# A change to a kernel

A Trainium2 kernel in raw Bass. Each change is traced through the code before it is run; then its result is given, and at the end why.

## The inputs

From the reference program:

~~~python
kernel_name = 'mk_decoder_postln_d1_seqx_r8_d43e91'
~~~

The reference program's inputs, by name, type and shape:

~~~text
x: float32 [8, 128, 256]
ctx_2048: float32 [8, 128, 256]
L0_attn_W: float32 [512, 256]
L0_attn_b: float32 [512]
L0_xattn_time_decay: float32 [256]
L0_xattn_time_first: float32 [256]
L0_ffn_W_up: float32 [1024, 256]
L0_ffn_b_up: float32 [1024]
L0_ffn_W_down: float32 [128, 1024]
L0_ffn_b_down: float32 [128]
L0_ffn_W_q: float32 [1024, 128]
L0_ffn_keys: float32 [8, 45, 2, 64]
L0_ffn_down_embed: float32 [2048, 128]
L0_ffn_up_embed: float32 [2048, 256]
~~~

## The kernel

This version passes the check below. Parts that the changes do not touch are left out, as marked.

~~~python
from contextlib import ExitStack
import concourse.bass as bass
from concourse import mybir
F32 = mybir.dt.float32
BF16 = mybir.dt.bfloat16
I32 = mybir.dt.int32
U32 = mybir.dt.uint32
ALU = mybir.AluOpType
ACT = mybir.ActivationFunctionType
AX_X = mybir.AxisListType.X
P = 128
def decoder_kernel(nc, xT_in, ctxT_in, attn_WT, attn_b, time_decay, time_first, W_upT, b_up, W_downT, b_down,
                   W_q, keys_T, down_embed_T, up_embed, out, a_scratch):
    D, TOK = xT_in.shape
    T = out.shape[1]
    KC = D // P
    PAR = 2
    GT = PAR * T
    GROUPS = TOK // GT
# ... lines 20 to 24 left out
    HEADS = QC
    HALVES = 2
    K8 = 8
    SLOTS = HEADS * K8
    NB = 16
    NROW = P
    BANKP = 16
    NBANK = T // BANKP
    NQ = 4
    QP = T // NQ
    TILES = P // (PAR * NB)
    QUADS = BANKP // TILES
    EPS = 1e-5
    NEG = -1e38
    half_rows = (slice(0, SLOTS), slice(SLOTS, 2 * SLOTS))
    assert 2 * SLOTS == P and PAR * NB * BANKP == 512 and D == 256
    with ExitStack() as ctx:
        def sb(name, shape, dt):
            return ctx.enter_context(nc.sbuf_tensor(name, shape, dt))
        def sem(name):
            return ctx.enter_context(nc.semaphore(name))
# ... lines 46 to 92 left out
        NS = PAR * SLOTS
# ... lines 94 to 96 left out
        pick = scr[:, 4 * W:6 * W].bitcast(BF16).rearrange("p (x i s) -> p x i s", i=K8, s=SLOTS)
        index = scr[:, 2 * W:4 * W].bitcast(BF16).rearrange("p (x i s) -> p x i s", i=K8, s=SLOTS)
        sc = sb("sc", [P, PAR, HEADS, K8], F32)
        pk = sb("pk", [P, PAR, HEADS, K8], U32)
        rank = sb("rank", [P, PAR, HALVES, SLOTS], BF16)
        pij = scr[:, 0:2 * NS].bitcast(U32).rearrange("p (r x s) -> p r x s", r=PAR, x=HALVES)
        ixy = scr[:, 2 * NS:4 * NS].rearrange("p (r x s) -> p r x s", r=PAR, x=HALVES)
        flat = sb("flat", [P, NS], I32)
        ab_i = sb("ab_i", [P, 2, NS], I32)
        bp = sb("bp", [P, 2, NS], F32)
        a16 = sb("a16", [P, NS], BF16)
        esc = sb("esc", [P, PAR * HEADS, K8], F32)
        esum = sb("esum", [P, PAR * HEADS], F32)
        bT = sb("bT", [P, T], BF16)
        pT = sb("pT", [P, T], F32)
        oh_row = sb("oh_row", [P, T, P], BF16)
        at_setup = oh_row[:, :, :].rearrange("p t s -> p (t s)").bitcast(F32)
        wq = at_setup[:, 0:QC * P].rearrange("p (c d) -> p c d", c=QC)
        keys = at_setup[:, QC * P:QC * P + PH * HH * NK].rearrange("p (c k) -> p c k", c=PH)
# ... lines 116 to 127 stand in the diff
        wcol = sb("wcol", [P, 2, 3, PAR * NB, QP], BF16)
        stats = sb("stats", [P, PAR, 6], F32)
# ... lines 130 to 143 stand in the diff
        s_ctx_first = sem("ctx_of_first_group_loaded")
        s_x = sem("x_loaded")
# ... lines 146 to 154 left out
        s_zeros = sem("zeros_ready")
# ... lines 156 to 161 left out
        s_mix_step = sem("mixer_vector_step")
# ... lines 163 to 190 left out
        s_abp = sem("slots_ready")
# ... lines 192 to 194 left out
        s_ib = [sem(f"rows_broadcast_quarter{n}") for n in range(NQ)]
        s_ohr = sem("onehot_row_ready")
        s_ohrT = [sem(f"onehots_turned_quarter{n}") for n in range(NQ)]
        s_z = sem("z_ready")
        s_zpart = [sem(f"z_part{part}_stored") for part in range(3)]
# ... lines 200 to 205 stand in the diff
        s_gsum = sem("gathered_summed")
        s_m = sem("expert_input_ready")
# ... lines 208 to 216 left out
        s_ob = sem("out_normed")
        s_store = sem("out_stored")
        BASE, DMA_BASE = 1, 16
        primed = (s_keep, s_y, s_slotT, s_abpT, s_zpart[2], s_g, s_a, s_ast, s_out, s_ob)
        def first_group(g):
            return isinstance(g, int) and g == 0
        def load_inputs(eng, g, s_x, s_ctx):
            cols = bass.ds(g * GT, GT)
            eng.dma_start(xT[:, :, :], xT_in.rearrange("(k p) t -> p k t", p=P)[:, :, cols]).then_inc(s_x, 16)
            eng.dma_start(vT[:, :, :], ctxT_in.rearrange("(k p) t -> p k t", p=P)[:, :, cols]).then_inc(s_ctx, 16)
        block = ctx.enter_context(nc.Block())
        @block.sync
        def _(sp):
            load_inputs(sp, 0, s_x_first, s_ctx_first)
            sp.dma_start(wa[:, :, :], attn_WT.rearrange("(k p) d -> p k d", p=P)).then_inc(s_w_attn, 16)
            sp.dma_start(wup[:, :, :], W_upT.rearrange("(k p) d -> p k d", p=P)).then_inc(s_w_up, 16)
# ... lines 233 to 239 stand in the diff
            sp.dma_start(ue[:, :, :].rearrange("p b d -> p (b d)"),
                         up_embed.rearrange("(a b) d -> a (b d)", b=NB)).then_inc(s_w_up_embed, 16)
            def rows(g):
                sp.wait_ge(s_abp, g + 1)
                sp.dma_start(a_scratch[bass.ds(g, 1), :, :].rearrange("o t s -> t (o s)"), a16[:, :]).then_inc(s_scr, 16)
                sp.wait_ge(s_a, g * NBANK + BASE)
                sp.wait_ge(s_scr, g * 16 + 16)
                for n in range(NQ):
                    pairs = slice(n * QP, (n + 1) * QP)
                    sp.dma_start(oh_row[:, pairs, :].rearrange("p t s -> p (t s)"),
                                 a_scratch[bass.ds(g, 1), pairs, :].rearrange("o t s -> o (t s)").broadcast_to([P, QP * P])
                                 ).then_inc(s_ib[n], 16)
            def turn_rows(g, n):
# ... lines 253 to 259 stand in the diff
            def store(g):
                sp.wait_ge(s_ob, g * PAR + PAR + BASE)
                sp.dma_start(out.rearrange("(g r) t d -> g t r d", r=PAR)[bass.ds(g, 1)].rearrange("o t r d -> (o t) r d"),
                             ob[:, :, :]).then_inc(s_store, 16)
            def one_round(experts, mixers, ahead):
                turn_rows(experts, 2)
                turn_rows(experts, 3)
                rows(mixers)
# ... lines 268 to 270 left out
            rows(0)
# ... lines 272 to 278 left out
            sp.wait_ge(s_store, 16 * GROUPS + DMA_BASE)
        @block.gpsimd
        def _(pool):
            for s in primed:
                pool.sem_inc(s, BASE)
# ... lines 284 to 288 left out
            nc.gpsimd.memset(aa[:, 0:1], 0.0)
            nc.gpsimd.memset(bb[:, 0:1], 0.0)
# ... lines 291 to 302 stand in the diff
            nc.gpsimd.iota(iota_b[:, :, :], [[1, NB], [0, QP]], base=0, channel_multiplier=0,
                           allow_small_or_imprecise_dtypes=True).then_inc(s_tables, 1)
            nc.gpsimd.memset(wcol[:, :, :, :, :], 0.0).then_inc(s_tables, 1)
            def load(g):
                if first_group(g):
                    return
                pool.wait_ge(s_y, g * 2 + BASE)
                load_inputs(pool, g, s_x, s_ctx)
            def wkv3(g):
                pool.wait_ge(s_ea, g + 1)
                if first_group(g):
                    pool.wait_ge(s_ctx_first, 16)
                else:
                    pool.wait_ge(s_ctx, g * 16)
                nc.gpsimd.tensor_tensor(num, ea[:, W:2 * W], vT[:, :, :].rearrange("p k t -> p (k t)"), ALU.mult)
                pool.wait_ge(s_aa, g + 1)
                nc.gpsimd.tensor_tensor(uk, ea[:, 0:W], aa[:, 0:W], ALU.mult).then_inc(s_num, 1)
                pool.wait_ge(s_num, g * 2 + 1)
                nc.gpsimd.tensor_tensor(num, num, uk, ALU.add).then_inc(s_num, 1)
            def one_round(experts, mixers, ahead):
                if ahead is not None:
                    wkv3(ahead)
                if ahead is not None and ahead + 1 < GROUPS:
# ... lines 326 to 334 left out
        def _(act):
# ... lines 336 to 359 left out
            def mean(g, n):
                act.wait_ge(s_cen, g * 2 + n + 1)
                nc.scalar.activation(warm[:, 0:1], eps[:, 0:1], ACT.Sqrt)
                nc.scalar.activation(sq[:, :, :], (x1, x2)[n][:, :, :], ACT.Square).then_inc(s_sq, 1)
            def var(g, n):
                act.wait_ge(s_var, g * 2 + n + 1)
                nc.scalar.activation(rstd[:, :], ps_ln[:, GT:2 * GT], ACT.Sqrt, bias=eps[:, 0:1]).then_inc(s_rstd, 1)
                if n == 1:
                    nc.scalar.activation(warm[:, 0:1], eps[:, 0:1], ACT.Silu)
# ... lines 369 to 379 left out
            def keep(g):
# ... lines 381 to 383 left out
                nc.scalar.copy(x2keep[:, :, :], x2[:, :, :]).then_inc(s_keep, 1)
            def up(g, j):
                act.wait_ge(s_up, g * (CC // 2) + j + 1)
                for c in (2 * j, 2 * j + 1):
                    ps = ps_ring[j][:, (c % 2) * GT:(c % 2 + 1) * GT]
                    last = nc.scalar.activation(h1[:, c, :], ps, ACT.Silu, bias=bup[:, c:c + 1])
                last.then_inc(s_h1, 1)
            def down(g):
                if first_group(g):
                    act.wait_ge(s_w_down, 32)
                act.wait_ge(s_down, g + 1)
                nc.scalar.activation(hT[:, :], ps_ln[:, 0:GT], ACT.Identity, bias=bdn[:, 0:1]).then_inc(s_h, 1)
            def score_weights():
                act.wait_ge(s_keyq, 1)
                for hf in range(HALVES):
                    last = nc.scalar.copy(score_w[:, hf, :], ps_pair[hf][:, 0:HEADS * NK])
                last.then_inc(s_score_w, 1)
            def indices(g):
                act.wait_ge(s_simused, g * PAR + PAR)
                for r in range(PAR):
                    for hf in range(HALVES):
                        last = nc.scalar.copy(
                            index[:, r * HALVES + hf].rearrange("p i (h k) -> p i h k", h=HEADS),
                            sidx[:, r, hf].rearrange("p h i -> p i h").unsqueeze(3).broadcast_to([P, K8, HEADS, K8]))
                last.then_inc(s_index, 1)
            def z(g, n, part):
# ... lines 410 to 418 stand in the diff
                        z(g, i - part, part)
            def choose2(g):
                act.wait_ge(s_top, g + 1)
                nc.scalar.activation(esc[:, :, :], esc[:, :, :], ACT.Exp).then_inc(s_esc, 1)
            def slots(g):
                act.wait_ge(s_abpT, g + 1 + BASE)
                nc.scalar.copy(bT[:, :], ps_ln[:, 0:T])
                nc.scalar.copy(pT[:, :], ps_ln[:, T:2 * T]).then_inc(s_slotT, 1)
            def weigh(g, half_of):
                c = slice(half_of * T // 2, (half_of + 1) * T // 2)
                act.wait_ge(s_m, g * 2 + half_of + 1)
                nc.scalar.activation(wr[:, 0, c], zs[:, c], ACT.Silu).then_inc(s_tw, 1)
            def spread(g, n):
                act.wait_ge(s_a, g * NBANK + n + 1 + BASE)
                if n == 0:
                    act.wait_ge(s_store, g * 16 + DMA_BASE)
                if n >= 2:
                    act.wait_ge(s_turn, g * NBANK + n - 1)
                nc.scalar.copy(AT[:, n % 2, :], ps_pair[n % 2][:, :]).then_inc(s_at, 1)
            def turned(g, n):
# ... lines 439 to 450 stand in the diff
                for n in range(4):
                    up(mixers, n)
                down(mixers)
                if ahead is not None:
                    attn(ahead)
# ... lines 456 to 462 left out
                if ahead is not None:
                    mean(ahead, 0)
                spread(experts, 7)
                turned(experts, 6)
                if ahead is not None:
                    var(ahead, 0)
# ... lines 469 to 491 left out
            mean(0, 1)
            var(0, 1)
# ... lines 494 to 499 left out
            mean(1, 0)
            indices(0)
            var(1, 0)
# ... lines 503 to 509 left out
                z_step(0, i)
            slots(0)
# ... lines 512 to 517 stand in the diff
            for n in range(1, NBANK):
                spread(GROUPS - 1, n)
                turned(GROUPS - 1, n - 1)
            turned(GROUPS - 1, NBANK - 1)
            out_stats(GROUPS - 1, 0)
            out_stats(GROUPS - 1, 1)
        @block.vector
        def _(dve):
# ... lines 526 to 529 left out
            def stepper(step_sem, per_group):
                count = [0]
                def step(g, ins, before_plain=False):
                    count[0] += 1
                    ins.then_inc(step_sem, 1)
                    dve.wait_ge(step_sem, g * per_group + count[0])
                    if before_plain:
                        carry_wait()
                def restart():
                    assert count[0] in (0, per_group), count[0]
# ... lines 540 to 546 stand in the diff
                return t[:, :, :].rearrange("p k t -> p (k t)")
            def mean(g, n):
                dve.wait_ge(s_mean, g * 2 + n + 1)
                nc.vector.tensor_tensor((x1, x2)[n][:, :, :], y[:, :, :],
                                        ps_ln[:, 0:GT].unsqueeze(1).broadcast_to([P, KC, GT]),
                                        ALU.subtract).then_inc(s_cen, 1)
            def var(g, n):
                d = (x1, x2)[n]
                dve.wait_ge(s_rstd, g * 2 + n + 1)
                (first_step, mix_step)[n](g, nc.vector.reciprocal(rstd[:, :], rstd[:, :]))
                dve.wait_ge(s_cen, g * 2 + n + 1)
                nc.vector.tensor_tensor(d[:, :, :], d[:, :, :], rstd[:, :].unsqueeze(1).broadcast_to([P, KC, GT]),
                                        ALU.mult).then_inc(s_ln, 1)
            def scan(g):
                if first_group(g):
                    dve.wait_ge(s_neg, 1)
                    nc.vector.tensor_scalar(w_neg[:, :], w_neg[:, :], -1.0, None, ALU.mult).then_inc(s_setup, 1)
# ... lines 564 to 566 left out
                first_step(g, nc.vector.tensor_tensor_scan(flat2(y), gates[:, :, :].rearrange("p s t -> p (s t)"),
                                                           values, 0.0, ALU.mult, ALU.add))
                nc.vector.tensor_tensor(y[:, :, :], y[:, :, :], xT[:, :, :], ALU.add).then_inc(s_y, 1)
# ... lines 570 to 592 left out
            def wkv2(g):
# ... lines 594 to 600 left out
                dve.wait_ge(s_keep, g + BASE)
                nc.vector.tensor_tensor_scan(aa[:, 1:W + 1], eb[:, 0:W], kv, 0.0, ALU.mult, ALU.add).then_inc(s_aa, 1)
                wkv_step(g, nc.vector.tensor_tensor_scan(bb[:, 1:W + 1], eb[:, 0:W], eb[:, W:2 * W], 0.0,
                                                         ALU.mult, ALU.add))
            def wkv3(g):
                dve.wait_ge(s_ea, g + 1)
                wkv_step(g, nc.vector.tensor_tensor(den, ea[:, 0:W], bb[:, 0:W], ALU.mult))
                wkv_step(g, nc.vector.tensor_tensor(den, den, ea[:, W:2 * W], ALU.add))
                wkv_step(g, nc.vector.reciprocal(den, den))
                dve.wait_ge(s_num, g * 2 + 2)
                wkv_step(g, nc.vector.tensor_tensor(num, num, den, ALU.mult))
                nc.vector.tensor_tensor(flat2(y), num, k, ALU.add).then_inc(s_y, 1)
            def best(g, r):
                dve.wait_ge(s_sim, g * PAR + r + 1)
                carry_wait()
                for hf in range(HALVES):
                    ps = ps_ring[2 * r + hf]
                    for h in range(HEADS):
                        last = nc.vector.max(sval[:, r, hf, h, :], ps[:, h * NK:(h + 1) * NK])
                mix_step(g, last, True)
                for hf in range(HALVES):
                    ps = ps_ring[2 * r + hf]
                    for h in range(HEADS):
                        last = nc.vector.max_index(sidx[:, r, hf, h, :], sval[:, r, hf, h, :],
                                                   ps[:, h * NK:(h + 1) * NK])
                last.then_inc(s_simused, 1)
# ... lines 627 to 632 stand in the diff
                        sval[:, r, 0].unsqueeze(3).broadcast_to([P, HEADS, K8, K8]),
                        sval[:, r, 1].unsqueeze(2).broadcast_to([P, HEADS, K8, K8]), ALU.add)
                mix_step(g, last, True)
# ... lines 636 to 638 left out
                mix_step(g, last)
            def choose2(g):
# ... lines 641 to 646 left out
                mix_step(g, last)
            def choose3(g):
                pkf = pk[:, :, :, :].rearrange("p r h k -> p r (h k)")
                nc.vector.tensor_scalar(pij[:, :, 0, :], pkf, 3, None, ALU.logical_shift_right)
                mix_step(g, nc.vector.tensor_scalar(pij[:, :, 1, :], pkf, K8 - 1, None, ALU.bitwise_and))
                mix_step(g, nc.vector.tensor_copy(rank[:, :, :, :], pij[:, :, :, :]))
                ranks = rank[:, :, :, :].rearrange("p r x s -> p (r x) s")
                mix_step(g, nc.vector.tensor_tensor(
                    pick, ranks.unsqueeze(2).broadcast_to([P, PAR * HALVES, K8, SLOTS]),
                    rank_id[:, :, :].unsqueeze(1).broadcast_to([P, PAR * HALVES, K8, SLOTS]), ALU.is_equal))
                dve.wait_ge(s_index, g + 1)
                mix_step(g, nc.vector.tensor_tensor(pick, pick, index, ALU.mult))
                mix_step(g, nc.vector.tensor_tensor(pick[:, :, 0:4], pick[:, :, 0:4], pick[:, :, 4:8], ALU.add))
                mix_step(g, nc.vector.tensor_tensor(pick[:, :, 0:2], pick[:, :, 0:2], pick[:, :, 2:4], ALU.add))
                mix_step(g, nc.vector.tensor_tensor(ixy[:, :, :, :].rearrange("p r x s -> p (r x) s"),
                                                    pick[:, :, 0], pick[:, :, 1], ALU.add))
                mix_step(g, nc.vector.scalar_tensor_tensor(flat[:, :].rearrange("p (r s) -> p r s", r=PAR),
                                                           ixy[:, :, 0, :], float(NK), ixy[:, :, 1, :],
                                                           ALU.mult, ALU.add))
            def choose4(g):
                nc.vector.tensor_scalar(ab_i[:, 0, :], flat[:, :], 4, None, ALU.arith_shift_right)
# ... lines 668 to 673 stand in the diff
                mix_step(g, nc.vector.reciprocal(esum[:, :], esum[:, :]))
                nc.vector.tensor_tensor(bp[:, 1, :].rearrange("p (s k) -> p s k", k=K8), esc[:, :, :],
                                        esum[:, :].unsqueeze(2).broadcast_to([P, PAR * HEADS, K8]),
                                        ALU.mult).then_inc(s_abp, 1)
            def col(g):
                dve.wait_ge(s_tables, 2)
                dve.wait_ge(s_slotT, g + 1 + BASE)
                dve.wait_ge(s_a, g * NBANK + BASE)
                for n in range(NQ):
                    last = nc.vector.tensor_tensor(
# ... lines 684 to 709 stand in the diff
                exp_step(g, nc.vector.tensor_copy(w3[:, 0, c], wr[:, 0, c]))
                exp_step(g, nc.vector.tensor_tensor(wr[:, 1, c], wr[:, 0, c], w3[:, 0, c], ALU.subtract))
                exp_step(g, nc.vector.tensor_copy(w3[:, 1, c], wr[:, 1, c]))
                exp_step(g, nc.vector.tensor_tensor(w3[:, 2, c], wr[:, 1, c], w3[:, 1, c], ALU.subtract))
            def wcols(g, n):
                dve.wait_ge(s_a, g * NBANK + max(n - 1, 0) * 2 + BASE)
                c = slice(n * QP, (n + 1) * QP)
                for r, rows in enumerate(half_rows):
                    last = nc.vector.tensor_tensor(
                        wcol[rows, n % 2, :, r * NB:(r + 1) * NB, :],
                        oh_col[rows, :, c].unsqueeze(1).broadcast_to([SLOTS, 3, NB, QP]),
                        w3[rows, :, c].unsqueeze(2).broadcast_to([SLOTS, 3, NB, QP]), ALU.mult)
                last.then_inc(s_wcol, 1)
            def out_stats(g, r):
                dve.wait_ge(s_out, g * PAR + r + 1 + BASE)
                exp_step(g, nc.vector.bn_stats(stats[:, r, :], ps_out[r][:, 0:D]), True)
                nc.vector.bn_aggr(mv[:, r, :], stats[:, r, :]).then_inc(s_vo, 1)
            def out_norm(g, r):
# ... lines 728 to 731 left out
                nc.vector.tensor_scalar(ob[:, r, :], ps_out[r][:, 0:D], mv[:, r, 0:1], vo[:, r:r + 1],
                                        ALU.subtract, ALU.mult).then_inc(s_ob, 1)
            def restart():
                first_restart()
                mix_restart()
# ... lines 737 to 757 stand in the diff
                if ahead is not None:
                    scan(ahead)
                wcols(experts, 3)
                if ahead is not None:
                    mean(ahead, 0)
                choose1(mixers)
                choose2(mixers)
                if ahead is not None:
                    var(ahead, 0)
                choose3(mixers)
                choose4(mixers)
                if ahead is not None:
                    wkv1(ahead)
# ... lines 771 to 781 stand in the diff
                out_norm(experts, 1)
                restart()
            scan(0)
            mean(0, 0)
            var(0, 0)
# ... lines 787 to 789 left out
            wkv3(0)
            mean(0, 1)
            var(0, 1)
# ... lines 793 to 795 left out
            mean(1, 0)
            choose1(0)
            var(1, 0)
            choose2(0)
            choose3(0)
            choose4(0)
            wkv1(1)
# ... lines 803 to 827 stand in the diff
            out_stats(GROUPS - 1, 1)
            out_norm(GROUPS - 1, 0)
            out_norm(GROUPS - 1, 1)
            restart()
        @block.tensor
        def _(pe):
            def mm(out_, lhsT, rhs, start, stop):
                return nc.tensor.matmul(out_, lhsT, rhs, start=start, stop=stop)
            def attn(g):
                if first_group(g):
                    pe.wait_ge(s_w_attn, 16)
# ... lines 839 to 846 stand in the diff
                                  wa[:, k, d * P:(d + 1) * P], xT[:, k, :], k == 0, k == KC - 1)
                    if d % KC == KC - 1:
                        last.then_inc(s_params, 1)
            def mean(g, n):
                if first_group(g):
                    pe.wait_ge(s_const, 1)
                if n == 1:
                    pe.wait_ge(s_slotT, g + BASE)
                pe.wait_ge(s_y, g * 2 + n + 1 + BASE)
                for k in range(KC):
                    last = mm(ps_ln[:, 0:GT], mean_w[:, :], y[:, k, :], k == 0, k == KC - 1)
                last.then_inc(s_mean, 1)
            def var(g, n):
                pe.wait_ge(s_sq, g * 2 + n + 1)
                for k in range(KC):
                    last = mm(ps_ln[:, GT:2 * GT], mean_w[:, :], sq[:, k, :], k == 0, k == KC - 1)
                last.then_inc(s_var, 1)
            def up(g, j):
                if first_group(g):
# ... lines 866 to 873 stand in the diff
                        last = mm(ps_ring[j][:, (c % 2) * GT:(c % 2 + 1) * GT],
                                  wup[:, k, c * P:(c + 1) * P], x2[:, k, :], k == 0, k == KC - 1)
                last.then_inc(s_up, 1)
            def down(g):
                if first_group(g):
                    pe.wait_ge(s_w_down, 32)
                for c in range(CC):
                    if c % 2 == 0:
                        pe.wait_ge(s_h1, g * (CC // 2) + c // 2 + 1)
                    last = mm(ps_ln[:, 0:GT], wdn[:, c, :], h1[:, c, :], c == 0, c == CC - 1)
                last.then_inc(s_down, 1)
            def score_weights():
                pe.wait_ge(s_w_query, 48)
                for c in range(QC):
                    hf, hp = c // (QC // 2), c % (QC // 2)
                    last = mm(ps_pair[hf][:, hp * HH * NK:(hp + 1) * HH * NK], wq[:, c, :], keys[:, c, :], True, True)
                last.then_inc(s_keyq, 1)
            def sim(g, r):
                if first_group(g):
                    pe.wait_ge(s_score_w, 1)
                pe.wait_ge(s_h, g + 1)
                for hf in range(HALVES):
                    last = mm(ps_ring[2 * r + hf][:, 0:HEADS * NK], hT[:, r * T:(r + 1) * T], score_w[:, hf, :],
                              True, True)
                last.then_inc(s_sim, 1)
            def z(g, n):
                if first_group(g):
# ... lines 901 to 904 left out
                if n >= 4:
                    pe.wait_ge(s_zpart[2], g * NBANK + n - 3 + BASE)
                for j in range(2):
                    last = mm(ps_ring[n % 4][:, j * GT:(j + 1) * GT], deT[:, :, 2 * n + j], hT[:, :], j == 0, j == 1)
                last.then_inc(s_z, 1)
# ... lines 910 to 916 stand in the diff
                    z(g, i)
                for part in range(2):
                    if 0 <= i - 1 - part < NBANK:
                        z_rest(g, i - 1 - part, part)
            def slots(g):
                pe.wait_ge(s_abp, g + 1)
                if not (isinstance(g, int) and g == GROUPS - 1):
                    pe.wait_ge(s_ln, g * 2 + 3)
                for i in range(2):
                    last = nc.tensor.transpose(ps_ln[:, i * T:(i + 1) * T], bp[:, i, :], ident[:, :])
                last.then_inc(s_abpT, 1)
            def gather(g, n):
                if n == 0:
                    pe.wait_ge(s_zpart[2], g * NBANK + NBANK + BASE)
# ... lines 931 to 947 stand in the diff
                if n >= 2:
                    pe.wait_ge(s_at, g * NBANK + n - 1)
                for q in range(QUADS):
                    for part in range(3):
                        for j in range(TILES):
                            t = (n * QUADS + q) * TILES + j
                            last = mm(ps_pair[n % 2][j * PAR * NB:(j + 1) * PAR * NB, q * P:(q + 1) * P],
                                      wcol[:, (t // QP) % 2, part, :, t % QP],
                                      oh_rowT[t // QP][:, t % QP, :], part == 0, part == 2)
                last.then_inc(s_a, 1)
            def turn(g, n):
                if n == 0 and not (isinstance(g, int) and g > GROUPS - 3):
                    pe.wait_ge(s_gv, g + 3)
                pe.wait_ge(s_at, g * NBANK + n + 1)
                pe.wait_ge(s_ast, g * NBANK + n + BASE)
                for q in range(QUADS):
                    last = nc.tensor.transpose(ps_turn[:, q * P:(q + 1) * P], AT[:, n % 2, q * P:(q + 1) * P], ident[:, :])
                last.then_inc(s_turn, 1)
            def outp(g, n):
                r, quarter = n // 4, n % 4
                if n == 0 and not (isinstance(g, int) and g > GROUPS - 3):
                    pe.wait_ge(s_gv, g + 3)
                if n == 0:
                    pe.wait_ge(s_ast, g * NBANK + NBANK + BASE)
                    pe.wait_ge(s_keep, g + 1 + BASE)
                    pe.wait_ge(s_ob, g * PAR + BASE)
                    for rr in range(PAR):
                        for k in range(KC):
                            last = nc.tensor.matmul(ps_out[rr][:, k * P:(k + 1) * P], x2keep[:, k, rr * T:(rr + 1) * T],
                                                    ident[:, :], start=k == 0, stop=False, skip_group_check=True)
                    last.then_inc(s_kept_used, 1)
                for b in range(quarter * NB // 4, (quarter + 1) * NB // 4):
                    last = nc.tensor.matmul(ps_out[r][:, 0:D], A[:, r, b, :], ue[:, b, :],
                                            start=False, stop=b == NB - 1, skip_group_check=True)
# ... lines 982 to 993 stand in the diff
                sim(mixers, 0)
                sim(mixers, 1)
                if ahead is not None:
                    attn(ahead)
# ... lines 998 to 1001 left out
                if ahead is not None:
                    mean(ahead, 0)
# ... lines 1004 to 1007 left out
                if ahead is not None:
                    var(ahead, 0)
# ... lines 1010 to 1020 left out
            mean(0, 0)
            var(0, 0)
            mean(0, 1)
            var(0, 1)
# ... lines 1025 to 1031 left out
            mean(1, 0)
            var(1, 0)
            for i in range(10):
                z_step(0, i)
# ... lines 1036 to 1043 stand in the diff
                turn(GROUPS - 1, n - 1)
            turn(GROUPS - 1, NBANK - 1)
            for n in range(8):
                outp(GROUPS - 1, n)
def kernel(x, ctx_2048, L0_attn_W, L0_attn_b, L0_xattn_time_decay, L0_xattn_time_first, L0_ffn_W_up, L0_ffn_b_up,
# ... lines 1049 to 1054 left out
    def cols(a):
        a = np.asarray(a)
        return lay(a.reshape(-1, P).T)
    x, ctx_2048 = np.asarray(x), np.asarray(ctx_2048)
    B, T, D = x.shape
    heads, nk, halves, dk = L0_ffn_keys.shape
    arrays = {
        "xT_in": lay(x.reshape(B * T, D).T),
        "ctxT_in": lay(ctx_2048.reshape(B * T, D).T),
        "attn_WT": lay(np.asarray(L0_attn_W).T),
# ... lines 1065 to 1084 left out
~~~

## The check

Each version is built for the chip and then run in the instruction-level simulator with its race detector on. The run must end, and the outputs must be finite and agree with the reference within bounds. A version can fail by a data race, a semaphore race, a deadlock, NaN or inf, wrong values, a read of memory that it has not written, or a refusal by the build. The simulator fills memory that was never written with NaN and refuses most reads of bytes that still belong to an earlier tile.

## Change 1, to the kernel above

~~~diff
--- before.py
+++ after.py
@@ -116,12 +116,11 @@
         oh_rowT_own = sb("oh_rowT", [P, 2, QP, NROW], BF16)
         oh_rowT = [oh_rowT_own[:, n] for n in range(2)] + [oh_row[:, n * QP:(n + 1) * QP, :] for n in range(2)]
         oh_col = sb("oh_col", [P, NB, T], BF16)
-        Z3 = sb("Z3", [P, 3, NB, GT], BF16)
+        Z3 = sb("Z3", [P, 3, NQ, NB * PAR, QP], BF16)
         neg_ident = sb("neg_ident", [P, P], BF16)
         A_own = sb("A", [P, T, PAR, NB], F32)
         A = A_own[:, :, :, :].rearrange("p t r b -> p r b t")
         AT = sb("AT", [P, 2, QUADS * P], F32)
-        zsel_own = sb("zsel", [P, QP, NB], F32)
         zs = sb("zs", [P, T], F32)
         wr = sb("wr", [P, 2, T], F32)
         w3 = sb("w3", [P, 3, T], BF16)
@@ -130,14 +129,24 @@
         mv = sb("mv", [P, PAR, 2], F32)
         vo = sb("vo", [P, PAR], F32)
         spare = sb("spare", [P, 64], F32)
-        zsel = (zsel_own[:, :, :], AT[:, 1, :].rearrange("p (t b) -> p t b", b=NB))
+        zsel = (q.rearrange("p (q s) -> p q s", s=P), AT[:, 1, :].rearrange("p (q s) -> p q s", s=P))
         ob = AT[:, 0, :].rearrange("p (r d) -> p r d", r=PAR)
-        Z_of = [Z3[:, part].rearrange("p b (r t) -> p t r b", r=PAR) for part in range(3)]
+        Z_in = [Z3[:, part].rearrange("p q c t -> p c q t") for part in range(3)]
+        Z_of = [Z3[:, part] for part in range(3)]
+        b16 = sb("b16", [P, NS], BF16)
+        BLOCK = PAR * NB
+        neg_pick = sb("neg_pick", [P, BLOCK, PAR * NB], BF16)
+        lane = sb("lane", [P, 1], I32)
+        col_id = sb("col_id", [P, 1], F32)
+        b_at = sb("b_at", [P, 2, QUADS, P], BF16)
+        tile_of = sb("tile_of", [P, TILES], F32)
         bank = [ctx.enter_context(nc.psum_tensor(f"bank{i}", [P, 512], F32)) for i in range(8)]
         ps_pair = (bank[2], bank[1])
         ps_out = (bank[0], bank[1])
         ps_ring = (bank[3], bank[4], bank[6], bank[7])
-        ps_gather = (bank[6], bank[7], bank[2], bank[1])
+        ps_gather = (bank[3], bank[6], bank[2], bank[1])
+        ps_table = (bank[4], bank[7])
+        ps_zs = bank[0][:, 0:T]
         ps_ln = bank[5]
         ps_turn = bank[0]
         s_x_first = sem("x_of_first_group_loaded")
@@ -200,6 +209,11 @@
         s_zrest = [sem(f"z_rest{part}_ready") for part in range(2)]
         s_keep = sem("x2_kept")
         s_kept_used = sem("kept_x2_used")
+        s_col = sem("column_onehots_ready")
+        s_pick = sem("token_picks_step")
+        s_lane = sem("lane_in_tile_ready")
+        s_table = sem("columns_spread_over_lanes")
+        s_b_at = sem("lane_columns_stored")
         s_wkv_step = sem("wkv_vector_step")
         s_g = sem("gathered_ready")
         s_gused = sem("gathered_used")
@@ -233,7 +247,7 @@
             sp.dma_start(wdn[:, :, :], W_downT.rearrange("(k p) d -> p k d", p=P)).then_inc(s_w_down, 16)
             sp.dma_start(bdn[:, :], b_down).then_inc(s_w_down, 16)
             sp.dma_start(wq[:, :, :], W_q.rearrange("(c p) d -> p c d", p=P)).then_inc(s_w_query, 16)
-            sp.wait_ge(s_zeros, 3)
+            sp.wait_ge(s_zeros, 5)
             for hh in range(HH):
                 sp.dma_start(keys[hh * DK:(hh + 1) * DK, :, hh * NK:(hh + 1) * NK], keys_T[hh]).then_inc(s_w_query, 16)
             sp.dma_start(deT[:, :, :].rearrange("p a b -> p (a b)"), down_embed_T).then_inc(s_w_down_embed, 16)
@@ -253,7 +267,7 @@
                 if n < 2:
                     sp.wait_ge(s_ohr, g * NQ + n + 1)
                 else:
-                    sp.wait_ge(s_g, g * NQ + NQ + BASE)
+                    sp.wait_ge(s_g, g * NBANK + NBANK + BASE)
                     sp.wait_ge(s_ohrT[n - 2], g * 16 + 16)
                 sp.dma_start_transpose(oh_rowT[n], oh_row[:, n * QP:(n + 1) * QP, :].rearrange("p t s -> p (t s)")
                                        ).then_inc(s_ohrT[n], 16)
@@ -291,12 +305,25 @@
             nc.gpsimd.memset(mean_w[:, :], 1.0 / D).then_inc(s_const, 1)
             nc.gpsimd.memset(ident[:, :], 0.0).then_inc(s_zeros, 1)
             nc.gpsimd.memset(neg_ident[:, :], 0.0).then_inc(s_zeros, 1)
-            pool.wait_ge(s_zeros, 2)
+            nc.gpsimd.memset(tile_of[:, :], 1.0).then_inc(s_zeros, 1)
+            pool.wait_ge(s_zeros, 3)
+            nc.gpsimd.affine_select(out=tile_of[:, :], in_=tile_of[:, :], compare_op=ALU.is_ge, fill=0.0, base=0,
+                                    pattern=[[-PAR * NB, TILES]], channel_multiplier=1).then_inc(s_zeros, 1)
+            pool.wait_ge(s_zeros, 4)
+            nc.gpsimd.affine_select(out=tile_of[:, :], in_=tile_of[:, :], compare_op=ALU.is_ge, fill=0.0,
+                                    base=PAR * NB - 1, pattern=[[PAR * NB, TILES]], channel_multiplier=-1)
+            nc.gpsimd.iota(lane[:, :], [[0, 1]], base=0, channel_multiplier=1)
             nc.gpsimd.affine_select(out=neg_ident[:, :], in_=neg_ident[:, :], compare_op=ALU.not_equal, fill=-1.0,
                                     base=0, pattern=[[-1, P]], channel_multiplier=1)
             nc.gpsimd.affine_select(out=ident[:, :], in_=ident[:, :], compare_op=ALU.not_equal, fill=1.0,
                                     base=0, pattern=[[-1, P]], channel_multiplier=1).then_inc(s_const, 1)
             nc.gpsimd.memset(keys[:, :, :], 0.0).then_inc(s_zeros, 1)
+            nc.gpsimd.memset(neg_pick[:, :, :], 0.0).then_inc(s_pick, 1)
+            for i in range(P // BLOCK):
+                pool.wait_ge(s_pick, i + 1)
+                nc.gpsimd.affine_select(out=neg_pick[:, :, :], in_=neg_pick[:, :, :], compare_op=ALU.not_equal,
+                                        fill=-1.0, base=-i * BLOCK, pattern=[[-1, BLOCK], [0, PAR * NB]],
+                                        channel_multiplier=1).then_inc(s_pick, 1)
             nc.gpsimd.iota(rank_id[:, :, :], [[1, K8], [0, SLOTS]], base=0, channel_multiplier=0,
                            allow_small_or_imprecise_dtypes=True)
             nc.gpsimd.iota(row_id[:, :], [[0, 1]], base=0, channel_multiplier=1, allow_small_or_imprecise_dtypes=True)
@@ -410,9 +437,9 @@
                 ready = (s_z, s_zrest[0], s_zrest[1])[part]
                 act.wait_ge(ready, g * NBANK + n + 1)
                 if n == 0 and part == 0:
-                    act.wait_ge(s_g, g * NQ + BASE)
-                nc.scalar.copy(Z3[:, part, 2 * n:2 * n + 2, :].rearrange("p b t -> p (b t)"),
-                               ps_ring[n % 4][:, :]).then_inc(s_zpart[part], 1)
+                    act.wait_ge(s_g, g * NBANK + BASE)
+                nc.scalar.copy(Z_in[part][:, 4 * n:4 * n + 4],
+                               ps_ring[n % 4][:, :].rearrange("p (c q t) -> p c q t", c=4, t=QP)).then_inc(s_zpart[part], 1)
             def z_step(g, i):
                 for part in range(3):
                     if 0 <= i - part < NBANK:
@@ -439,12 +466,21 @@
                 act.wait_ge(s_turn, g * NBANK + n + 1)
                 nc.scalar.copy(A[:, :, :, n * BANKP:(n + 1) * BANKP].rearrange("p r b t -> p t r b"),
                                ps_turn[:, :].rearrange("p (t r b) -> p t r b", t=BANKP, r=PAR)).then_inc(s_ast, 1)
+            def lane_columns(g, n):
+                act.wait_ge(s_table, g * NBANK + n + 1)
+                if n >= 2:
+                    act.wait_ge(s_gused, g * NBANK + n - 1)
+                nc.scalar.copy(b_at[:, n % 2], ps_table[n % 2][:, :].rearrange("p (q s) -> p q s", s=P)).then_inc(s_b_at, 1)
             def out_stats(g, r):
                 if r == PAR - 1:
                     act.wait_ge(s_vo, g * PAR + PAR)
                     nc.scalar.activation(vo[:, :], mv[:, :, 1], ACT.Sqrt, bias=eps[:, 0:1]).then_inc(s_ro, 1)
             def one_round(experts, mixers, ahead):
+                for n in range(6):
+                    lane_columns(experts, n)
                 mean(mixers, 1)
+                lane_columns(experts, 6)
+                lane_columns(experts, 7)
                 var(mixers, 1)
                 weigh(experts, 0)
                 weigh(experts, 1)
@@ -512,6 +548,8 @@
             wkv1(1)
             for g in range(GROUPS - 1):
                 one_round(g, g + 1, g + 2 if g + 2 < GROUPS else None)
+            for n in range(NBANK):
+                lane_columns(GROUPS - 1, n)
             weigh(GROUPS - 1, 0)
             weigh(GROUPS - 1, 1)
             spread(GROUPS - 1, 0)
@@ -540,7 +578,7 @@
                     count[0] = 0
                 return step, restart
             first_step, first_restart = stepper(s_first_step, 3)
-            mix_step, mix_restart = stepper(s_mix_step, 18)
+            mix_step, mix_restart = stepper(s_mix_step, 17)
             wkv_step, wkv_restart = stepper(s_wkv_step, 6)
             exp_step, exp_restart = stepper(s_exp_step, 11)
             def flat2(t):
@@ -627,6 +665,9 @@
             def choose1(g):
                 if first_group(g):
                     dve.wait_ge(s_tables, 1)
+                    nc.vector.tensor_scalar(lane[:, :], lane[:, :], PAR * NB - 1, None, ALU.bitwise_and).then_inc(s_lane, 1)
+                    dve.wait_ge(s_lane, 1)
+                    nc.vector.tensor_scalar(col_id[:, :], lane[:, :], -1.0, None, ALU.mult)
                 for r in range(PAR):
                     last = nc.vector.tensor_tensor(
                         sums[:, r].rearrange("p h (i j) -> p h i j", i=K8),
@@ -668,6 +709,9 @@
                 mix_step(g, nc.vector.tensor_scalar(ab_i[:, 1, :], flat[:, :], NB - 1, None, ALU.bitwise_and))
                 dve.wait_ge(s_abpT, g + BASE)
                 nc.vector.tensor_copy(a16[:, :], ab_i[:, 0, :])
+                for r in range(PAR):
+                    nc.vector.tensor_scalar(b16[:, r * SLOTS:(r + 1) * SLOTS], ab_i[:, 1, r * SLOTS:(r + 1) * SLOTS],
+                                            float(PAR), float(r), ALU.mult, ALU.add)
                 nc.vector.tensor_copy(bp[:, 0, :], ab_i[:, 1, :])
                 dve.wait_ge(s_esc, g + 1)
                 mix_step(g, nc.vector.tensor_reduce(esum[:, :], esc[:, :, :], AX_X, ALU.add))
@@ -684,26 +728,24 @@
                         oh_col[:, :, n * QP:(n + 1) * QP],
                         bT[:, n * QP:(n + 1) * QP].unsqueeze(1).broadcast_to([P, NB, QP]),
                         iota_b[:, :, :], ALU.is_equal)
-                mix_step(g, last)
+                last.then_inc(s_col, 1)
+                dve.wait_ge(s_col, g + 1)
             def row(g, n):
                 dve.wait_ge(s_ib[n], g * 16 + 16)
                 o = oh_row[:, n * QP:(n + 1) * QP, :]
                 nc.vector.tensor_scalar(o, o, row_id[:, 0:1], None, ALU.is_equal).then_inc(s_ohr, 1)
             def gather(g, n):
-                dve.wait_ge(s_g, g * NQ + n + 1 + BASE)
+                dve.wait_ge(s_g, g * NBANK + n + 1 + BASE)
+                dve.wait_ge(s_b_at, g * NBANK + n + 1)
                 if n >= 2:
-                    dve.wait_ge(s_gsum, g * NQ + n - 1)
-                nc.vector.tensor_tensor(
-                    zsel[n % 2], ps_gather[n][:, :].rearrange("p (t b) -> p t b", b=NB),
-                    oh_col[:, :, n * QP:(n + 1) * QP].rearrange("p b t -> p t b"), ALU.mult).then_inc(s_gused, 1)
-            def gather_sum(g, n):
-                dve.wait_ge(s_gused, g * NQ + n + 1)
-                nc.vector.tensor_reduce(zs[:, n * QP:(n + 1) * QP], zsel[n % 2], AX_X,
-                                        ALU.add).then_inc(s_gsum, 1)
+                    dve.wait_ge(s_gsum, g * NBANK + n - 1)
+                nc.vector.scalar_tensor_tensor(
+                    zsel[n % 2], b_at[:, n % 2], col_id[:, 0:1],
+                    ps_gather[n % 4][:, :].rearrange("p (q s) -> p q s", s=P), ALU.is_equal, ALU.mult).then_inc(s_gused, 1)
             def weigh1(g, half_of):
                 c = slice(half_of * T // 2, (half_of + 1) * T // 2)
-                dve.wait_ge(s_gsum, g * NQ + half_of * 2 + 2)
-                nc.vector.tensor_tensor(zs[:, c], zs[:, c], pT[:, c], ALU.mult).then_inc(s_m, 1)
+                dve.wait_ge(s_gsum, g * NBANK + half_of * 4 + 4)
+                nc.vector.tensor_tensor(zs[:, c], ps_zs[:, c], pT[:, c], ALU.mult).then_inc(s_m, 1)
             def weigh2(g, half_of):
                 c = slice(half_of * T // 2, (half_of + 1) * T // 2)
                 dve.wait_ge(s_tw, g * 2 + half_of + 1)
@@ -737,21 +779,25 @@
                 exp_restart()
             def one_round(experts, mixers, ahead):
                 gather(experts, 0)
+                gather(experts, 1)
+                wkv3(mixers)
+                row(experts, 2)
+                row(experts, 3)
+                gather(experts, 2)
+                gather(experts, 3)
                 mean(mixers, 1)
-                gather_sum(experts, 0)
-                gather(experts, 1)
-                gather_sum(experts, 1)
+                gather(experts, 4)
+                gather(experts, 5)
                 weigh1(experts, 0)
                 var(mixers, 1)
+                gather(experts, 6)
+                gather(experts, 7)
+                col(experts)
                 weigh2(experts, 0)
-                gather(experts, 2)
-                gather_sum(experts, 2)
                 wcols(experts, 0)
-                wcols(experts, 1)
-                gather(experts, 3)
-                gather_sum(experts, 3)
                 weigh1(experts, 1)
                 weigh2(experts, 1)
+                wcols(experts, 1)
                 best(mixers, 0)
                 wcols(experts, 2)
                 best(mixers, 1)
@@ -771,11 +817,6 @@
                     wkv2(ahead)
                 row(mixers, 0)
                 row(mixers, 1)
-                if ahead is not None:
-                    wkv3(ahead)
-                row(mixers, 2)
-                row(mixers, 3)
-                col(mixers)
                 out_stats(experts, 0)
                 out_stats(experts, 1)
                 out_norm(experts, 0)
@@ -803,25 +844,22 @@
             row(0, 0)
             row(0, 1)
             wkv2(1)
-            wkv3(1)
-            row(0, 2)
-            row(0, 3)
-            col(0)
             restart()
             for g in range(GROUPS - 1):
                 one_round(g, g + 1, g + 2 if g + 2 < GROUPS else None)
-            for n in range(2):
+            row(GROUPS - 1, 2)
+            row(GROUPS - 1, 3)
+            col(GROUPS - 1)
+            for n in range(6):
                 gather(GROUPS - 1, n)
-                gather_sum(GROUPS - 1, n)
             weigh1(GROUPS - 1, 0)
             weigh2(GROUPS - 1, 0)
+            gather(GROUPS - 1, 6)
+            gather(GROUPS - 1, 7)
             wcols(GROUPS - 1, 0)
-            wcols(GROUPS - 1, 1)
-            for n in range(2, NQ):
-                gather(GROUPS - 1, n)
-                gather_sum(GROUPS - 1, n)
             weigh1(GROUPS - 1, 1)
             weigh2(GROUPS - 1, 1)
+            wcols(GROUPS - 1, 1)
             wcols(GROUPS - 1, 2)
             wcols(GROUPS - 1, 3)
             out_stats(GROUPS - 1, 0)
@@ -839,8 +877,8 @@
                     pe.wait_ge(s_x_first, 16)
                 else:
                     pe.wait_ge(s_x, g * 16)
-                if not (isinstance(g, int) and g < 3):
-                    pe.wait_ge(s_ob, g * PAR - 2 * PAR + BASE)
+                if g >= 2:
+                    pe.wait_ge(s_m, g * 2 - 2)
                 for d in range(2 * KC):
                     for k in range(KC):
                         last = mm((ps_ln, ps_out[0])[d // KC][:, (d % KC) * GT:(d % KC + 1) * GT],
@@ -866,8 +904,11 @@
                     pe.wait_ge(s_w_up, 16)
                 if j == 0:
                     pe.wait_ge(s_zpart[2], g * NBANK + BASE)
-                if j >= 2 and not first_group(g):
-                    pe.wait_ge(s_gused, (g - 1) * NQ + j - 1)
+                if not first_group(g):
+                    if j % 2 == 0:
+                        pe.wait_ge(s_gused, (g - 1) * NBANK + 5 + j // 2)
+                    else:
+                        pe.wait_ge(s_b_at, (g - 1) * NBANK + 7 + j // 2)
                 pe.wait_ge(s_ln, g * 2 + 2)
                 for c in (2 * j, 2 * j + 1):
                     for k in range(KC):
@@ -910,7 +951,7 @@
             def z_rest(g, n, part):
                 pe.wait_ge(s_zpart[part], g * NBANK + n + 1)
                 nc.tensor.matmul(ps_ring[n % 4][:, :], neg_ident[:, :],
-                                 Z3[:, part, 2 * n:2 * n + 2, :].rearrange("p b t -> p (b t)"),
+                                 Z_in[part][:, 4 * n:4 * n + 4],
                                  start=False, stop=True, skip_group_check=True).then_inc(s_zrest[part], 1)
             def z_step(g, i):
                 if i < NBANK:
@@ -931,17 +972,40 @@
                     pe.wait_ge(s_ast, g * NBANK + BASE)
                 if n == 3:
                     pe.wait_ge(s_ob, g * PAR + BASE)
-                pe.wait_ge(s_ohr, g * NQ + n + 1)
-                for i in range(QP):
-                    t = n * QP + i
+                if n >= 4:
+                    pe.wait_ge(s_gused, g * NBANK + n - 3)
+                if n % 2 == 0:
+                    pe.wait_ge(s_ohr, g * NQ + n // 2 + 1)
+                for q in range(QUADS):
                     for part in range(3):
-                        for r, rows in enumerate(half_rows):
-                            last = mm(ps_gather[n][rows, i * NB:(i + 1) * NB], oh_row[:, t, rows],
-                                      Z_of[part][:, t, r, :], part == 0, part == 2)
+                        for j in range(TILES):
+                            t = (n * QUADS + q) * TILES + j
+                            last = mm(ps_gather[n % 4][j * PAR * NB:(j + 1) * PAR * NB, q * P:(q + 1) * P],
+                                      Z_of[part][:, t // QP, :, t % QP], oh_row[:, t, :], part == 0, part == 2)
                 last.then_inc(s_g, 1)
+            def table(g, n):
+                if n == 0:
+                    pe.wait_ge(s_zpart[2], g * NBANK + NBANK + BASE)
+                    pe.wait_ge(s_abp, g + 1)
+                if n >= 2:
+                    pe.wait_ge(s_b_at, g * NBANK + n - 1)
+                for q in range(QUADS):
+                    t = (n * QUADS + q) * TILES
+                    block, u = slice(t // BLOCK * BLOCK, (t // BLOCK + 1) * BLOCK), t % BLOCK
+                    last = mm(ps_table[n % 2][:, q * P:(q + 1) * P],
+                              neg_pick[block, u:u + TILES, :].rearrange("p j c -> p (j c)"), b16[block, :], True, True)
+                last.then_inc(s_table, 1)
+            def gather_sum(g, n):
+                if n == 0:
+                    pe.wait_ge(s_ob, g * PAR + BASE)
+                pe.wait_ge(s_gused, g * NBANK + n + 1)
+                for q in range(QUADS):
+                    t = (n * QUADS + q) * TILES
+                    last = mm(ps_zs[:, t:t + TILES], zsel[n % 2][:, q, :], tile_of[:, :], True, True)
+                last.then_inc(s_gsum, 1)
             def spread(g, n):
                 if n == 0:
-                    pe.wait_ge(s_gused, g * NQ + NQ)
+                    pe.wait_ge(s_gused, g * NBANK + NBANK)
                 if n % 2 == 0:
                     pe.wait_ge(s_ohrT[n // 2], g * 16 + 16)
                     pe.wait_ge(s_wcol, g * NQ + n // 2 + 1)
@@ -982,12 +1046,28 @@
                 if quarter == 3:
                     last.then_inc(s_out, 1)
             def one_round(experts, mixers, ahead):
+                table(experts, 0)
+                table(experts, 1)
                 gather(experts, 0)
-                mean(mixers, 1)
                 gather(experts, 1)
-                var(mixers, 1)
+                table(experts, 2)
+                table(experts, 3)
                 gather(experts, 2)
                 gather(experts, 3)
+                gather_sum(experts, 0)
+                gather_sum(experts, 1)
+                mean(mixers, 1)
+                for n in range(4, 6):
+                    table(experts, n)
+                    gather(experts, n)
+                    gather_sum(experts, n - 2)
+                var(mixers, 1)
+                for n in range(6, 8):
+                    table(experts, n)
+                    gather(experts, n)
+                    gather_sum(experts, n - 2)
+                gather_sum(experts, 6)
+                gather_sum(experts, 7)
                 for j in range(4):
                     up(mixers, j)
                 down(mixers)
@@ -1036,8 +1116,16 @@
             slots(0)
             for g in range(GROUPS - 1):
                 one_round(g, g + 1, g + 2 if g + 2 < GROUPS else None)
-            for n in range(NQ):
+            table(GROUPS - 1, 0)
+            table(GROUPS - 1, 1)
+            gather(GROUPS - 1, 0)
+            gather(GROUPS - 1, 1)
+            for n in range(2, NBANK):
+                table(GROUPS - 1, n)
                 gather(GROUPS - 1, n)
+                gather_sum(GROUPS - 1, n - 2)
+            gather_sum(GROUPS - 1, NBANK - 2)
+            gather_sum(GROUPS - 1, NBANK - 1)
             spread(GROUPS - 1, 0)
             for n in range(1, NBANK):
                 spread(GROUPS - 1, n)
~~~

### Trace

1. Hunks in order.
 - Z3 becomes [P,3,NQ,32,QP]; `zsel_own` goes.
 - `zsel[0]` becomes `q`, `zsel[1]` stays on AT half 1. New: `b16`, `neg_pick`, `lane`, `col_id`, `b_at`, `tile_of`.
 - Gather banks become 3,6,2,1, table banks 4,7, and `ps_zs` is bank 0.
 - New semaphores `s_col`, `s_pick`, `s_lane`, `s_table`, `s_b_at`.
 - Sync: `s_zeros` 5, `s_g` counted by NBANK.
 - Pool builds `tile_of`, `lane`, `neg_pick`.
 - ACT: strided Z copy, `lane_columns`.
 - DVE: `col_id`, `b16`, masked `gather`, `weigh1` from PSUM, `col`/`row 2,3`/`wkv3` moved a round later, mix count 17.
 - PE: `gather`, `table`, `gather_sum`; waits in `attn` and `up` change.

2. Constants: PAR=2, NB=16, P=128 give TILES=4, QUADS=4. With T=128, NBANK=8, QP=32, GT=256. Column order of Z: bank n of z holds j,r,t, so c = 4n+2j+r = 2b+r. `b16 = 2*b + r` uses the same number, and its maximum of 31 is exact in bf16.

3. Does the table give the right lane values? `affine_select` puts -1 where p - 32i - x = 0, for i=0..3. `neg_pick[block, u:u+4, :]` is K=32, M=128, and gives -b16[t+j, s] on lane 32j+c. `col_id` is -(p & 31). For n=0, block 0:32 and u=0,4,8,12; n=7 has t=112..124, block 96:128, u=16..28. The mask selects lane c = 2b+r, and `tile_of` is 1 for 0 <= p-32j <= 31. `gather_sum` therefore yields zs[s, t+j], which is the old value. The four table matmuls of one n all use one row block, so no row-tile conflict arises among them.

4. Accumulation in `gather`: order q, part, j. Quadrant j finishes parts 0,1,2 of quad q before `part == 0` of q+1 clears that bank and quadrant. The Trainium skill's PSUM page makes the zero region bank by written quadrants and has only bits cleared there, so finished sums keep their data.

5. Setup. `s_zeros` reaches 3 by memsets, 4 by the first select, 5 by the keys memset, matching sync. The in-place selects wait 3 and 4. `neg_pick` waits 1..4 before each pass. PE reaches it through `s_abp`, after DVE waited on `s_tables`, incremented later on Pool. `lane` is waited with `s_lane` before `col_id`.

6. New operands. `scalar_tensor_tensor` has one PSUM input (`ps_gather`) and a [P,1] fp32 scalar; `weigh1` has one PSUM input. `Z_in[part][:, 4*n:4*n+4]` is a three-free-dim moving operand; the printed lines show no rule against it. `q` is defined on lines left out, so its lifetime against `num`, `den` and `k` cannot be settled.

7. Buffer reuse. `b_at[n%2]`, n=2 waits gused 1, n=7 waits 6: the gather two earlier. `table` n=2 waits b_at 1. `gather` n=4 waits gused 1, n=7 waits 4: same bank four earlier. `up` j=0 waits gused 5 (bank 3's last), j=2 waits 6; j=1 waits b_at 7, j=3 waits 8. All match. For `b16` rewritten by `choose4(mixers)`: DVE has already passed gather 7, which waited b_at 8, hence table 8.

8. Step counts. `mix_step` loses col's one: 18 to 17. `exp_step` has 8+2+1 = 11. `wkv_step` now spans a `restart()`; the printed `restart` calls first, mix and exp, and no wkv restart is among them. Where `wkv_restart` is called is left out.

9. Deadlock? DVE gather 2 needs b_at 3 (ACT, table 3, gused 1) and gsum 1 (PE, gused 1): met. PE `mean(mixers,1)` needs `s_y` from DVE `wkv3(mixers)`, which follows only gather 1. ACT's lane 7 before `var` needs table 8 and gused 6; PE table 7 needs gather_sum 4 (gused 5) and b_at 6: met, as gather 5 precedes DVE's `var`. PE gather 4 needs `s_ohr` 3 from `row(experts,2)`, issued before gather 2. No cycle is seen.

10. Bank 0 users: `ps_out[0]`, `ps_turn`, and now `ps_zs`. `attn(ahead)` waits `s_m >= g*2-2`, i.e. both weigh1 of group g-2. `turn` follows ACT's `spread(0)`, which follows `weigh(1)`, hence weigh1(1). The first gather_sum waits `s_ob`. Between users these orders hold.

11. Within the sum itself: does anything order `weigh1(experts, 0)` against later `gather_sum`? DVE runs gather 4, gather 5, then `weigh1`: `dve.wait_ge(s_gsum, g * NBANK + half_of * 4 + 4)`, reading `ps_zs[:, 0:64]`, all 128 partitions of bank 0. PE's `gather_sum(4)` waits only `s_gused >= g*8+5` and writes `ps_zs[:, 64:80]`, the same bank and all four quadrants. gused 5 arrives when gather 4 ends, before weigh1 begins.

12. Do PE's intervening instructions close it? Before gather_sum 4 stand `var(mixers,1)` (s_sq, from ACT after DVE mean, earlier than gather 4), table 6 (b_at 5), gather 6 (gused 3, ohr 4). None depends on weigh1(0). `gather_sum(5)` waits gused 6, met exactly when gather 5 ends and DVE starts weigh1. It also needs table 7 and gather 7, with b_at 6 and gused 4, again independent. `s_m` is read only by ACT `weigh` and by `attn`.

13. Disjoint columns do not excuse it: the PSUM page states that a TensorE write and a VectorE read in one bank and quadrant collide even at disjoint columns, and that the guard must be by bank. The tail repeats it: six gathers, `weigh1(GROUPS-1,0)`, while PE goes on to gather_sum 4 and 5. `weigh1(1)` waits gsum 8, after the last write, so only the first half is exposed.

14. Weighing: arithmetic, counts and bank rotations close. The open place is bank 0, read by `weigh1(…,0)` while `gather_sum` 4 and 5 may write it, in every group. Residual doubt: the overlap is in columns nobody shares, so only bank-level checking reports it; `q` also remains unseen. The forecast is a PSUM bank conflict.

Verdict before the run: it fails with a data race (chance of passing: 40 in 100).

### Result

The version failed with a data race.

~~~text
PsumBankConflict: PSUM bank conflict (core 0): PE WRITE(bank0) and the earlier DVE READ(bank0) both use PSUM bank 0, partitions 0-31, and nothing orders them: the earlier instruction is DVE instruction #186 and engine PE is only synchronized with DVE instructions through #184.
Prior Instruction I-1211 : DVE TensorTensor wait:S[gathered_summed]>=4 out=[dt.float32@zs_set:[[128, 128], [1, 64]]] in=[dt.float32@bank0_set:[[512, 128], [1, 64]], dt.float32@pT_set:[[128, 128], [1, 64]]] op=AluOpType.mult  update:S[expert_input_ready]++1
Current Instruction I-2686 :  PE Matmult wait:S[gathered_used]>=5 out=[dt.float32@bank0_set+64:[[512, 128], [1, 4]]] in=[dt.float32@tile_of_set:[[4, 128], [1, 4]], dt.float32@scr_set+2560:[[4096, 128], [1, 128]]] start_tensor_calc=True stop_tensor_calc=True tile_size=(128, 128) tile_position=(0, 0) 
~~~

## Why change 1 failed

Another version passed the same check. Against the failing version:

~~~diff
--- before.py
+++ after.py
@@ -998,6 +998,8 @@
             def gather_sum(g, n):
                 if n == 0:
                     pe.wait_ge(s_ob, g * PAR + BASE)
+                if n == 4:
+                    pe.wait_ge(s_m, g * 2 + 1)
                 pe.wait_ge(s_gused, g * NBANK + n + 1)
                 for q in range(QUADS):
                     t = (n * QUADS + q) * TILES
~~~

The cause is a missing PE wait on the DVE read of bank 0.

`weigh1(experts, 0)` starts once `s_gsum` reaches 4 and reads `ps_zs[:, 0:64]`. `gather_sum` for n = 4 waits only on `s_gused` ≥ 5 and writes `ps_zs[:, 64:80]`. Columns differ, but bank 0 and all four quadrants are shared.

DVE issues gather 4, gather 5, then `weigh1`. The fifth `s_gused` increment therefore covers gather 4, two instructions before the read. This fits the message: PE is synchronized through #184, the read is #186, and the matmul writes `bank0_set+64` under `wait:S[gathered_used]>=5`. `gather_sum(5)` needs only gather 5, so it adds no cover.

The deciding rule stands in the Trainium skill's PSUM page: guard by bank and quadrant, not by address.

The repair adds `if n == 4: pe.wait_ge(s_m, g * 2 + 1)`. `s_m` rises twice a group, so 2g+1 means the first `weigh1` of group g has completed. Sums 4 to 7 follow on PE's in-order matmuls. Sums 0 to 3 were already covered by `s_gsum` ≥ 4. This is a cure.

A chip can be harmed (not run): on overlap that page gives `PSUM_COLLISION`, status 1004, and mostly wrong data for the reader, even at disjoint columns. Before the change the token sums were DVE reductions into SBUF `zs`, so this pair did not exist.

The trace in hindsight. Steps 11 to 13 decided it, naming the pair in the message: `weigh1` on half 0 against `gather_sum` 4.

The recount holds: n = 4 gives t = 64 to 79, `table` 6 waits `s_b_at` 5, `gather` 6 waits `s_gused` 3 and `s_ohr` 4, and none of these depends on `weigh1`.



The doubt in step 14, that only bank-level checking reports it, is borne out by the message. The lifetime of `q` in step 6, the `wkv_step` restart in step 8 and the 1 in "8+2+1 = 11" rested on left-out lines. The passing version keeps those parts and adds only the wait, so the simulator raised no fault there; that settles nothing about a chip.

To carry over. When a change makes PE fill a PSUM bank in pieces while DVE reads finished pieces, check that each later PE write waits on that read's completion, by bank and quadrant; a semaphore raised by an earlier DVE instruction does not cover it.
